# A change to a kernel

A Trainium2 kernel in raw Bass. Each change is traced through the code before it is run; then its result is given, and at the end why.

## The inputs

The reference program's inputs, by name, type and shape:

~~~text
x: float32 [16, 112, 256]
ctx_1024: float32 [16, 375, 256]
L0_xattn_Wq: float32 [256, 256]
L0_xattn_bq: float32 [256]
L0_xattn_Wk: float32 [256, 256]
L0_xattn_bk: float32 [256]
L0_xattn_Wv: float32 [256, 256]
L0_xattn_bv: float32 [256]
L0_ffn_w_router: float32 [256, 8]
L0_ffn_w_gating: float32 [256, 8]
L0_ffn_w_gate: float32 [8, 256, 1024]
L0_ffn_w_up: float32 [8, 256, 1024]
L0_ffn_w_down: float32 [8, 1024, 256]
~~~

## The kernel

This version passes the check below. Parts that the changes do not touch are left out, as marked.

~~~python
import concourse.bass as bass
from concourse import mybir
from contextlib import ExitStack
def xattn_ffn_kernel(nc, x, ctx, wq, bq, wk, bk, wv, bv, w_router, w_gating, w_gate, w_up, w_down, out):
    fp32, fp32r = mybir.dt.float32, mybir.dt.float32r
    ALU, ACT, AX = mybir.AluOpType, mybir.ActivationFunctionType, mybir.AxisListType
    B, TQ, D = x.shape
    TK = ctx.shape[1]
    E, _, F = w_gate.shape
    P = 128
    DK = D // P
    KT = 3
    KP = TK // KT
    SK = TK + TK % 2
    PAIRS = B // 2
    TP = 2 * TQ
    T = B * TQ
    CH = 4
    TC = T // CH
    BC = B // CH
    HALVES = 2
    FH = F // HALVES
    FT = FH // P
    STEPS = HALVES * CH * FT
    LAG = 2
    HS = 4
    EARLY = 2 * FT
    SCALE = float(D) ** -0.5
    EPS = 1e-5
    TEMP = 0.1
    DMA = 16
    x_v = x.rearrange("b q d -> q b d")
    out_v = out.rearrange("b q d -> q b d")
    ctx_v = ctx.rearrange("(n two) (p t) d -> n p two (t d)", two=2, t=KT)
# ... lines 35 to 37 left out
    cw_dram = nc.dram_tensor("cw_dram", (E, T), fp32).ap()
    es = ExitStack()
    with es:
        def sb(name, shape, dt=fp32):
            return es.enter_context(nc.sbuf_tensor(name, shape, dt))
        def sem(name):
            return es.enter_context(nc.semaphore(name))
        def at_least(engine, semaphore, count):
            if not isinstance(count, int) or count > 0:
                engine.wait_ge(semaphore, count)
        ident = sb("ident", [P, P])
        ones = sb("ones", [P, TQ])
        eps_c = sb("eps_c", [TQ, B])
# ... lines 51 to 69 left out
        h_in_lo = sb("h_in_lo", [P, DK, T], fp32r)
        w_raw = sb("w_raw", [P, 3, DK * FH])
        w_hi = sb("w_hi", [P, HALVES, 3, DK * FH], fp32r)
        w_lo = sb("w_lo", [P, HALVES, 3, DK * FH], fp32r)
        cn_hi, cn_lo = [w[0:KP, HALVES - 1, :, :].rearrange("p a n -> p (a n)")[:, 0:4 * KT * D]
                        .rearrange("p (s b t d) -> p s b t d", s=2, b=2, t=KT) for w in (w_hi, w_lo)]
        ct_hi = sb("ct_hi", [P, 2, DK, SK], fp32r)
        ct_lo = sb("ct_lo", [P, 2, DK, SK], fp32r)
        shared = sb("shared", [P, 4 * KT * D])
        ctx_nat = shared[0:KP, :].rearrange("p (s b n) -> p s b n", s=2, b=2)
        xt_hi = sb("xt_hi", [P, DK, TP], fp32r)
        xt_lo = sb("xt_lo", [P, DK, TP], fp32r)
        q_hi = sb("q_hi", [P, DK, TP], fp32r)
        q_lo = sb("q_lo", [P, DK, TP], fp32r)
        at_hi = sb("at_hi", [P, DK, TP], fp32r)
        at_lo = sb("at_lo", [P, DK, TP], fp32r)
        pt_hi = sb("pt_hi", [KP, 2, KT, TQ], fp32r)
        pt_lo = sb("pt_lo", [KP, 2, KT, TQ], fp32r)
        st_hi = sb("st_hi", [P, DK, TP], fp32r)
        st_lo = sb("st_lo", [P, DK, TP], fp32r)
# ... lines 90 to 104 left out
        lg_top = sb("lg_top", [TQ, B * 2])
        lg_sum = sb("lg_sum", [TQ, B * 2])
        cw = sb("cw", [TQ, B, E])
        cw_sum = sb("cw_sum", [TQ, B])
        cw_t = sb("cw_t", [TQ, E, B])
        cw_rows = sb("cw_rows", [P, TQ])
        cw_all = shared[:, 0:T]
        acc = sb("acc", [P, DK, T])
        acc_f = acc[:, :, :].rearrange("p k t -> p (k t)")
        ctx_raw = acc_f[0:KP, 0:2 * KT * D].rearrange("p (b n) -> p b n", b=2)
        at0 = 2 * KT * D
        xn = acc_f[0:TQ, at0:at0 + 2 * D].rearrange("p (b n) -> p b n", b=2)
        at0 += 2 * D
        probs = acc_f[0:TQ, at0:at0 + 2 * TK].rearrange("p (b n) -> p b n", b=2)
        at0 += 2 * TK
        mix = acc_f[0:TQ, at0:at0 + 2 * D].rearrange("p (b n) -> p b n", b=2)
        part = sb("part", [P, 2, DK, TC])
        part_f = part[:, :, :, :].rearrange("p s k t -> p (s k t)")
        q_prod = part_f[0:TQ, 5 * D:7 * D].rearrange("p (b n) -> p b n", b=2)
        xn2 = part_f[0:TQ, 0:2 * D].rearrange("p (b n) -> p b n", b=2)
# ... lines 125 to 133 left out
        ps = es.enter_context(nc.psum_tensor("ps", [P, 8, 512], fp32))
        ps_x = ps[:, 0, 0:DK * TP].rearrange("p (k t) -> p k t", k=DK)
        ps_c = ps[:, 1:3, 0:TK]
        ps_s = [ps[0:TQ, 3 + b, 0:SK] for b in range(2)]
        ps_p = [ps[0:KP, 5 + b, 0:KT * TQ].rearrange("p (t q) -> p t q", t=KT) for b in range(2)]
        ps_a = ps[0:TQ, 6, :].rearrange("p (b n) -> p b n", b=2)
        ps_at = ps[:, 6, 0:DK * TP].rearrange("p (k t) -> p k t", k=DK)
# ... lines 141 to 153 left out
        ps_y = [ps[0:TQ, 4 + 2 * i:6 + 2 * i, :] for i in range(2)]
        x_parts = [sem(f"x_part{i}") for i in range(4)]
        weights_in, biases_in, router_in = [sem("wq_in"), sem("wk_in")], sem("biases_in"), sem("router_in")
        wv_in, bv_in = sem("wv_in"), sem("bv_in")
        zeros_set, consts_set, lg_cleared = sem("zeros_set"), sem("consts_set"), sem("lg_cleared")
        wt_ready, wt_hi_done, wt_lo_done = sem("wt_ready"), sem("wt_hi_done"), sem("wt_lo_done")
        m_ready, m_hi_done, m_lo_done = sem("m_ready"), sem("m_hi_done"), sem("m_lo_done")
        b_hi_done, b_split_done, vb_ready, vb_summed, vb_done, q_bk_done = (
            sem(n) for n in ("b_hi_done", "b_split_done", "vb_ready", "vb_summed", "vb_done", "q_bk_done"))
        wv_hi_done, wv_lo_done = sem("wv_hi_done"), sem("wv_lo_done")
        xt_ready, ct_ready, q_ready = sem("xt_ready"), sem("ct_ready"), sem("q_ready")
        scores_ready, pt_ready, mix_ready = sem("scores_ready"), sem("pt_ready"), sem("mix_ready")
        at_ready, o_ready, x2t_ready, logits_ready = sem("at_ready"), sem("o_ready"), sem("x2t_ready"), sem("logits_ready")
        xt_hi_done, ct_hi_done, q_hi_done, probs_done = sem("xt_hi_done"), sem("ct_hi_done"), sem("q_hi_done"), sem("probs_done")
        pt_hi_done, mix_done, at_hi_done, st_hi_done = sem("pt_hi_done"), sem("mix_done"), sem("at_hi_done"), sem("st_hi_done")
        xt_lo_done, ct_lo_done, q_lo_done, pt_lo_done = sem("xt_lo_done"), sem("ct_lo_done"), sem("q_lo_done"), sem("pt_lo_done")
        at_lo_done, st_lo_done = sem("at_lo_done"), sem("st_lo_done")
        stats1_done, xn_done = sem("stats1_done"), sem("xn_done")
        stats2_done, xn2_done = sem("stats2_done"), sem("xn2_done")
        top_done, top_all_done, neg_top_done, mass_inverted = sem("top_done"), sem("top_all_done"), sem("neg_top_done"), sem("mass_inverted")
        x1_done, logits_done = sem("x1_done"), sem("logits_done")
        norm_step, bias1_done, bias2_done = sem("norm_step"), sem("bias1_done"), sem("bias2_done")
        bv_added, cn_hi_done, cn_lo_done = sem("bv_added"), sem("cn_hi_done"), sem("cn_lo_done")
        ctx_in, nat_in, h_in_done = sem("ctx_in"), sem("nat_in"), sem("h_in_done")
        cw_step, lg_exp, cw_ready, cw_rows_ready, cw_rows_done, cw_stored = (
            sem(n) for n in ("cw_step", "lg_exp", "cw_ready", "cw_rows_ready", "cw_rows_done", "cw_stored"))
        cw_in = [sem(f"cw_in{c}") for c in range(CH)]
        w_in, w_hi_begun, w_hi_done, w_done = sem("w_in"), sem("w_hi_begun"), sem("w_hi_done"), sem("w_done")
        gate_ready, up_ready, down_ready = sem("gate_ready"), sem("up_ready"), sem("down_ready")
        act_done, hid_done, hid_hi_done, hid_lo_done = sem("act_done"), sem("hid_done"), sem("hid_hi_done"), sem("hid_lo_done")
        part_done, acc_done = sem("part_done"), sem("acc_done")
        y_ready, y_done, end_ready, end_done, stored = (sem(n) for n in ("y_ready", "y_done", "end_ready", "end_done", "stored"))
        def inside(p):
            return not isinstance(p, int) or 0 <= p < PAIRS
        def three(w_high, w_low, m_high, m_low):
            return [(w_high, m_high), (w_high, m_low), (w_low, m_high)]
        def accumulate(dst, passes, first=True, last=True):
            for i, (w, m) in enumerate(passes):
                ins = nc.tensor.matmul(dst, w, m, start=first and i == 0, stop=last and i == len(passes) - 1)
            return ins
        def low(dst, src, high):
            return nc.vector.tensor_tensor(dst, src, high.bitcast(fp32), ALU.subtract)
        def half_weights(parts, half):
            gate = parts[:, half, 0, :].rearrange("p (k f) -> p k f", k=DK)
            up = parts[:, half, 1, :].rearrange("p (k f) -> p k f", k=DK)
            down = parts[:, half, 2, :].rearrange("p (t d) -> p t d", t=FT)
            return gate, up, down
        pieces = [(i, slice(j * 512, (j + 1) * 512)) for i in range(3) for j in range(DK * FH // 512)]
        block = es.enter_context(nc.Block())
        @block.sync
        def _(sp):
            for i, src in enumerate((wq, wk)):
                sp.dma_start(wqk_raw[i], src.rearrange("(k p) n -> p k n", p=P)).then_inc(weights_in[i], DMA)
            sp.dma_start(xs[:, 0:2, :], x_v[:, 0:2, :]).then_inc(x_parts[0], DMA)
            with nc.allow_non_contiguous_dma("a few short rows"):
                for i, src in enumerate((bq, bk)):
                    sp.dma_start(b_raw[:, i, :], src.rearrange("(k p) -> p k", p=P)).then_inc(biases_in, DMA)
            sp.dma_start(ctx_raw, ctx_v[0]).then_inc(ctx_in, DMA)
            sp.dma_start(xs[:, 2:4, :], x_v[:, 2:4, :]).then_inc(x_parts[1], DMA)
            sp.dma_start(bv_all, bv[None, :].broadcast_to((TQ, D))).then_inc(bv_in, DMA)
            sp.dma_start(wv_raw, wv.rearrange("(k p) n -> p k n", p=P)).then_inc(wv_in, DMA)
            with nc.allow_non_contiguous_dma("a few short rows"):
                for i, src in enumerate((w_router, w_gating)):
                    sp.dma_start(wr_raw[:, :, i * E:(i + 1) * E], src.rearrange("(k p) n -> p k n", p=P)).then_inc(router_in, DMA)
            sp.dma_start(xs[:, 4:8, :], x_v[:, 4:8, :]).then_inc(x_parts[2], DMA)
            def load_ctx(p):
                sp.wait_ge(ct_ready, 2 * p)
                sp.dma_start(ctx_raw, ctx_v[p]).then_inc(ctx_in, DMA)
            def load_nat(p):
                at_least(sp, nat_in, DMA * p)
                at_least(sp, cn_lo_done, 2 * (p - 1))
                sp.dma_start(ctx_nat[:, bass.ds(p % 2, 1)], ctx_v[p].rearrange("p (s b) n -> p s b n", s=1)).then_inc(nat_in, DMA)
            def keep_input(p):
                sp.wait_ge(st_hi_done, p + 1)
                sp.wait_ge(st_lo_done, p + 1)
                sp.dma_start(h_in_hi[:, :, bass.ds(p * TP, TP)].bitcast(fp32), st_hi[:, :, :].bitcast(fp32)).then_inc(h_in_done, DMA)
                sp.dma_start(h_in_lo[:, :, bass.ds(p * TP, TP)].bitcast(fp32), st_lo[:, :, :].bitcast(fp32)).then_inc(h_in_done, DMA)
            def load_weights(e, half):
                at_least(sp, w_done, 2 * e + half)
                for i, v in enumerate((gate_v, up_v)):
                    sp.dma_start(w_raw[:, i, :].rearrange("p (k f) -> p k f", k=DK), v[e, half]).then_inc(w_in, DMA)
                sp.dma_start(w_raw[:, 2, :].rearrange("p (t d) -> p t d", t=FT), down_v[e, half]).then_inc(w_in, DMA)
            def load_cw(e, c):
                sp.dma_start(cw_all[:, c * TC:(c + 1) * TC],
                             cw_dram[e, c * TC:(c + 1) * TC][None, :].broadcast_to((P, TC))).then_inc(cw_in[c], DMA)
            load_nat(0)
            sp.dma_start(xs[:, 8:B, :], x_v[:, 8:B, :]).then_inc(x_parts[3], DMA)
            load_ctx(1)
            load_nat(1)
            load_weights(0, 0)
            load_ctx(2)
            load_nat(2)
            load_ctx(3)
            load_nat(3)
            with sp.Fori(2, PAIRS - 2) as p:
                load_ctx(p + 2)
                load_nat(p + 2)
                keep_input(p - 2)
            load_weights(0, 1)
            for p in range(PAIRS - 4, PAIRS):
                keep_input(p)
            sp.wait_ge(cw_rows_done, 1)
            sp.dma_start(cw_dram.rearrange("e (b t) -> (e b) t", t=TQ), cw_rows[:, :]).then_inc(cw_stored, DMA)
            sp.wait_ge(cw_stored, DMA)
            for c in range(CH):
                load_cw(0, c)
            with sp.Fori(0, E - 1) as e:
                load_weights(e + 1, 0)
                load_weights(e + 1, 1)
# ... lines 263 to 272 left out
            sp.wait_ge(stored, DMA * (CH + 1))
        @block.gpsimd
        def _(pool):
            nc.gpsimd.memset(ident[:], 0.0).then_inc(zeros_set, 1)
            nc.gpsimd.memset(eps_c[:], EPS)
            nc.gpsimd.memset(power_c[:], -0.5)
            nc.gpsimd.memset(zero_c[:], 0.0)
            nc.gpsimd.memset(ones[:], 1.0)
            if SK > TK:
                for t in (ct_hi, ct_lo):
                    nc.gpsimd.memset(t[:, :, :, TK:SK].bitcast(fp32), 0.0)
            pool.wait_ge(zeros_set, 1)
            nc.gpsimd.affine_select(out=ident[:], in_=ident[:], compare_op=ALU.not_equal, fill=1.0, base=0,
                                    pattern=[[-1, P]], channel_multiplier=1).then_inc(consts_set, 1)
            pool.wait_ge(consts_set, 1)
            def norm_terms(mv, var, root, shift, bias, n, steps, done):
                nc.gpsimd.tensor_tensor(var, mv[:, :, 1], eps_c[:, 0:n], ALU.add).then_inc(norm_step, 1)
                pool.wait_ge(norm_step, steps + 1)
                nc.gpsimd.tensor_tensor(root, var, power_c[:, 0:n], ALU.pow).then_inc(norm_step, 1)
                pool.wait_ge(norm_step, steps + 2)
                nc.gpsimd.tensor_tensor(shift, mv[:, :, 0], root, ALU.mult).then_inc(norm_step, 1)
                pool.wait_ge(norm_step, steps + 3)
                nc.gpsimd.tensor_tensor(bias, zero_c[:, 0:n], shift, ALU.subtract).then_inc(done, 1)
            def norm2_terms(p, steps):
                pool.wait_ge(stats2_done, p + 1)
                norm_terms(mv2[:], var2[:], rstd2[:], shift2[:], bias2[:], 2, steps, bias2_done)
            def low_ctx(p):
                for b in range(2):
                    pool.wait_ge(cn_hi_done, 2 * p + b + 1)
                    nc.gpsimd.tensor_tensor(cn_lo[:, bass.ds(p % 2, 1), b, :, :], ctx_nat[:, bass.ds(p % 2, 1), b, :].rearrange("p s (t d) -> p s t d", t=KT),
                                            cn_hi[:, bass.ds(p % 2, 1), b, :, :].bitcast(fp32), ALU.subtract).then_inc(cn_lo_done, 1)
            def add_bv(p):
                pool.wait_ge(xn_done, p + 1)
                for b in range(2):
                    rows = xs[:, bass.ds(2 * p + b, 1), :]
                    ins = nc.gpsimd.tensor_tensor(rows, rows, bv_all[:, None, :], ALU.add)
                ins.then_inc(bv_added, 1)
            def low_weights(e, half, some=pieces):
                n = 2 * e + half
                pool.wait_ge(w_hi_done if some[-1] == pieces[-1] else w_hi_begun, n + 1)
                for i, s in some:
                    ins = nc.gpsimd.tensor_tensor(w_lo[:, half, i, s], w_raw[:, i, s], w_hi[:, half, i, s].bitcast(fp32), ALU.subtract)
                if some[-1] == pieces[-1]:
                    ins.then_inc(w_done, 1)
            def pair(p):
                if inside(p - 2):
                    norm2_terms(p - 2, 3 * (p + 2))
                if inside(p + 1):
                    add_bv(p + 1)
                if inside(p):
                    low_ctx(p)
            def norm1_terms(i, rows, stats):
                pool.wait_ge(stats1_done, stats)
                norm_terms(mv1[:, rows], var1[:, rows], rstd1[:, rows], shift1[:, rows], bias1[:, rows],
                           rows.stop - rows.start, 3 * i, bias1_done)
            norm1_terms(0, slice(0, 2), 1)
            norm1_terms(1, slice(2, 4), 2)
            norm1_terms(2, slice(4, 8), 4)
            pool.wait_ge(bv_in, DMA)
            add_bv(0)
            pair(0)
            low_weights(0, 0, pieces[:3])
            pair(1)
            norm1_terms(3, slice(8, B), 6)
            norm2_terms(0, 12)
            low_weights(0, 0, pieces[3:])
            add_bv(3)
            low_ctx(2)
            with pool.Fori(3, PAIRS - 2) as p:
                pair(p)
            for p in range(PAIRS - 2, PAIRS + 2):
                pair(p)
            def add_part(k, c):
                pool.wait_ge(part_done, k + 1)
                at_least(pool, acc_done, k - 2 * CH + 1)
                a = acc[:, :, c * TC:(c + 1) * TC]
                nc.gpsimd.tensor_tensor(a, a, part[:, c % 2, :, :], ALU.add).then_inc(acc_done, 1)
            def expert(e, first=False, last=False):
                if not first:
                    add_part(2 * CH * e - 1, CH - 1)
                low_weights(e, 1)
                if not first:
                    for c in range(CH):
                        add_part(2 * CH * e + c, c)
                if not last:
                    low_weights(e + 1, 0)
                for c in range(CH - 1):
                    add_part(2 * CH * e + CH + c, c)
# ... lines 361 to 365 left out
        def _(sc):
            def norm1(p):
                for b in range(2):
                    i = bass.ds(2 * p + b, 1)
                    ins = nc.scalar.activation(xn[:, b, :], xs[:, i, :], ACT.Identity, bias=bias1[:, i], scale=rstd1[:, i])
                ins.then_inc(xn_done, 1)
            def norm2(p):
                sc.wait_ge(bias2_done, p + 1)
                for b in range(2):
                    ins = nc.scalar.activation(xn2[:, b, :], xs[:, bass.ds(2 * p + b, 1), :], ACT.Identity,
                                               bias=bias2[:, b:b + 1], scale=rstd2[:, b:b + 1])
                ins.then_inc(xn2_done, 1)
            def xt_high(p):
                sc.wait_ge(xt_ready, p + 1)
                nc.scalar.copy(xt_hi[:], ps_x).then_inc(xt_hi_done, 1)
            def ct_high(p, b):
                sc.wait_ge(ct_ready, 2 * p + b + 1)
                nc.scalar.copy(ct_hi[:, b, :, 0:TK], ps_c).then_inc(ct_hi_done, 1)
            def q_high(p):
                sc.wait_ge(q_ready, p + 1)
                for j in range(DK):
                    ins = nc.scalar.activation(q_hi[:, j, :], ps_x[:, j, :], ACT.Identity, bias=qbias[:, j:j + 1])
                ins.then_inc(q_hi_done, 1)
            def exponentials(p):
                sc.wait_ge(neg_top_done, p + 1)
                for b in range(2):
                    nc.scalar.activation(probs[:, b, :], ps_s[b][:, 0:TK], ACT.Exp, bias=neg_top[:, b:b + 1],
                                         accum_out=mass[:, b:b + 1]).then_inc(probs_done, 1)
            def pt_high(p, b):
                sc.wait_ge(pt_ready, 2 * p + b + 1)
                nc.scalar.copy(pt_hi[:, b, :, :], ps_p[b]).then_inc(pt_hi_done, 1)
            def normalise(p):
                sc.wait_ge(mix_ready, p + 1)
                sc.wait_ge(mass_inverted, p + 1)
                for b in range(2):
                    ins = nc.scalar.activation(mix[:, b, :], ps_a[:, b, :], ACT.Identity, scale=inv_mass[:, b:b + 1])
                ins.then_inc(mix_done, 1)
            def at_high(p):
                sc.wait_ge(at_ready, p + 1)
                nc.scalar.copy(at_hi[:], ps_at).then_inc(at_hi_done, 1)
            def st_high(p):
                sc.wait_ge(x2t_ready, p + 1)
                at_least(sc, h_in_done, 2 * DMA * p)
                nc.scalar.copy(st_hi[:], ps_x2).then_inc(st_hi_done, 1)
            def cn_high(p):
                sc.wait_ge(nat_in, DMA * (p + 1))
                at_least(sc, mix_ready, p - 1)
                for b in range(2):
                    nc.scalar.copy(cn_hi[:, bass.ds(p % 2, 1), b, :, :],
                                   ctx_nat[:, bass.ds(p % 2, 1), b, :].rearrange("p s (t d) -> p s t d", t=KT)).then_inc(cn_hi_done, 1)
            def high_weights(e, half, some=pieces):
                n = 2 * e + half
                sc.wait_ge(w_in, 3 * DMA * (n + 1))
                at_least(sc, down_ready, CH * (n - 1))
                for i, s in some:
                    ins = nc.scalar.copy(w_hi[:, half, i, s], w_raw[:, i, s])
                ins.then_inc(w_hi_done if some[-1] == pieces[-1] else w_hi_begun, 1)
            def activate(e, s):
                n = STEPS * e + s
                sc.wait_ge(gate_ready, n + 1)
                at_least(sc, hid_done, n - 1)
                nc.scalar.activation(act[:, s % 2, :], ps_g[s % 2], ACT.Silu).then_inc(act_done, 1)
                sc.wait_ge(hid_done, n + 1)
                nc.scalar.copy(hs[:, 0, s % HS, :], hid[:, s % 2, :]).then_inc(hid_hi_done, 1)
# ... lines 430 to 446 left out
            sc.wait_ge(router_in, 2 * DMA)
            nc.scalar.copy(wr_hi[:], wr_raw[:]).then_inc(wv_hi_done, 1)
            def pair(p):
                if inside(p - 1):
                    pt_high(p - 1, 0)
                if inside(p + 1):
                    xt_high(p + 1)
                if inside(p - 1):
                    pt_high(p - 1, 1)
                second = isinstance(p, int) and p == 1
                if inside(p) and not second:
                    cn_high(p)
                if inside(p + 1):
                    ct_high(p + 1, 0)
                if second:
                    cn_high(p)
                if inside(p - 2):
                    norm2(p - 2)
                if inside(p - 1):
                    normalise(p - 1)
                if inside(p + 1):
                    ct_high(p + 1, 1)
                else:
                    exponentials(p)
                if inside(p - 1):
                    at_high(p - 1)
                if inside(p - 2):
                    st_high(p - 2)
                if inside(p + 1):
                    exponentials(p)
                if inside(p - 1) and not inside(p - 2):
                    high_weights(0, 0, pieces[3:])
                if not inside(p + 1):
                    activate(0, 0)
                if inside(p + 1):
                    q_high(p + 1)
                if not inside(p + 1):
                    activate(0, 1)
                if inside(p + 2):
                    sc.wait_ge(bias1_done, 4 if inside(p - 2) else 3)
                    sc.wait_ge(q_bk_done, p + 2)
                    norm1(p + 2)
            pair(0)
            high_weights(0, 0, pieces[:3])
            pair(1)
            with sc.Fori(2, PAIRS - 2) as p:
                pair(p)
            for p in range(PAIRS - 2, PAIRS):
                pair(p)
            last_pair = PAIRS - 1
            pt_high(last_pair, 0)
            pt_high(last_pair, 1)
# ... lines 499 to 514 left out
            def expert(e, first=False, last=False):
                for s in range(EARLY if first else 0, STEPS):
                    if s == (EARLY if first else LAG):
                        high_weights(e, 1)
                    if s == STEPS // 2 + LAG and not last:
                        high_weights(e + 1, 0)
                    activate(e, s)
# ... lines 522 to 526 left out
        def _(ve):
            def stats1(first, end):
                for b in range(first, end):
                    nc.vector.bn_stats(bn1[:, b, :], xs[:, b, :])
                nc.vector.drain()
                for b in range(first, end):
                    ins = nc.vector.bn_aggr(mv1[:, b, :], bn1[:, b, :])
                ins.then_inc(stats1_done, 1)
            def xt_low(p):
                ve.wait_ge(xt_hi_done, p + 1)
                low(xt_lo[:], ps_x, xt_hi[:]).then_inc(xt_lo_done, 1)
            def ct_low(p, b):
                ve.wait_ge(ct_hi_done, 2 * p + b + 1)
                low(ct_lo[:, b, :, 0:TK], ps_c, ct_hi[:, b, :, 0:TK]).then_inc(ct_lo_done, 1)
            def q_low(p):
                ve.wait_ge(q_hi_done, p + 1)
                for j in range(DK):
                    ins = nc.vector.scalar_tensor_tensor(q_lo[:, j, :], ps_x[:, j, :], qbias[:, j:j + 1],
                                                         q_hi[:, j, :].bitcast(fp32), ALU.add, ALU.subtract)
                ins.then_inc(q_lo_done, 1)
            def times_bk(p):
                nc.vector.drain()
                for b in range(2):
                    ins = nc.vector.tensor_tensor_reduce(q_prod[:, b, :], xn[:, b, :], v_row[:], 1.0, 0.0, ALU.mult, ALU.add,
                                                         accum_out=q_bk[:, b:b + 1])
                ins.then_inc(q_bk_done, 1)
# ... lines 553 to 562 left out
            def pt_low(p, b):
                ve.wait_ge(pt_hi_done, 2 * p + b + 1)
                low(pt_lo[:, b, :, :], ps_p[b], pt_hi[:, b, :, :]).then_inc(pt_lo_done, 1)
            def invert_mass(p):
                ve.wait_ge(probs_done, 2 * p + 2)
                nc.vector.reciprocal(inv_mass[:], mass[:]).then_inc(mass_inverted, 1)
            def at_low(p):
                ve.wait_ge(at_hi_done, p + 1)
                low(at_lo[:], ps_at, at_hi[:]).then_inc(at_lo_done, 1)
            def st_low(p):
                ve.wait_ge(st_hi_done, p + 1)
                low(st_lo[:], ps_x2, st_hi[:]).then_inc(st_lo_done, 1)
            def residual1(p):
                ve.wait_ge(o_ready, p + 1)
                ve.wait_ge(bv_added, p + 1)
                rows = xs[:, bass.ds(2 * p, 2), :]
                nc.vector.tensor_tensor(rows, rows, ps_o, ALU.add).then_inc(x1_done, 1)
            def stats2(p):
                nc.vector.drain()
                for b in range(2):
                    ins = nc.vector.bn_stats(bn2[:, b, :], xs[:, bass.ds(2 * p + b, 1), :])
                nc.vector.drain()
                for b in range(2):
                    ins = nc.vector.bn_aggr(mv2[:, b, :], bn2[:, b, :])
                ins.then_inc(stats2_done, 1)
            def keep_logits(p):
                ve.wait_ge(logits_ready, p + 1)
                nc.vector.tensor_copy(logits[:, bass.ds(2 * p, 2), :], ps_l).then_inc(logits_done, 1)
            def hidden(e, s):
                n = STEPS * e + s
                ve.wait_ge(act_done, n + 1)
                ve.wait_ge(up_ready, n + 1)
                at_least(ve, hid_hi_done, n - 1)
                nc.vector.tensor_tensor(hid[:, s % 2, :], act[:, s % 2, :], ps_u[s % 2], ALU.mult).then_inc(hid_done, 1)
                ve.wait_ge(hid_hi_done, n + 1)
                low(hs[:, 1, s % HS, :], hid[:, s % 2, :], hs[:, 0, s % HS, :]).then_inc(hid_lo_done, 1)
# ... lines 599 to 628 left out
            ct_low(0, 1)
            def pair(p):
                if inside(p - 1):
                    invert_mass(p - 1)
                    pt_low(p - 1, 0)
                    pt_low(p - 1, 1)
                if inside(p + 1):
                    xt_low(p + 1)
                if inside(p + 1):
                    ct_low(p + 1, 0)
                maxima(p)
                if inside(p + 1):
                    times_bk(p + 1)
                if inside(p - 1) and not inside(p - 2):
                    stats1(12, B)
                if inside(p - 1):
                    at_low(p - 1)
                if inside(p - 2):
                    st_low(p - 2)
                if inside(p + 1):
                    ct_low(p + 1, 1)
                else:
                    hidden(0, 0)
                    hidden(0, 1)
                if inside(p + 1):
                    q_low(p + 1)
                if inside(p - 1):
                    residual1(p - 1)
                if inside(p - 1) and inside(p + 1):
                    stats2(p - 1)
                if inside(p - 2):
                    keep_logits(p - 2)
# ... lines 661 to 689 left out
            lv = logits[:, :, :].rearrange("p b (two e) -> p (b two) e", two=2)
            ve.wait_ge(logits_done, PAIRS)
            nc.vector.tensor_reduce(lg_top[:], lv, AX.X, ALU.max).then_inc(cw_step, 1)
            ve.wait_ge(cw_step, 1)
# ... lines 694 to 716 left out
            def expert(e, first=False, last=False):
                for s in range(EARLY if first else 0, STEPS + (LAG if last else 0)):
# ... lines 719 to 721 left out
                    if turn is not None and not (last and s > STEPS):
# ... lines 723 to 726 left out
                        fresh = first and 0 <= i < CH
                        if not fresh:
                            at_least(ve, acc_done, k - 2 - CH + 1)
                        dst = acc[:, :, c * TC:(c + 1) * TC] if fresh else part[:, c % 2, :, :]
                        nc.vector.tensor_tensor(dst, ps_d[c % 2], cw_all[:, None, c * TC:(c + 1) * TC].broadcast_to((P, DK, TC)),
                                                ALU.mult).then_inc(part_done, 1)
                    if last and s > STEPS // 2 and s % FT == 0:
                        residual2((s - STEPS // 2) // FT - 1)
            def residual2(n):
                c = (n - 1) % CH
                ve.wait_ge(y_ready, n + 1)
                rows = xs[:, c * BC:(c + 1) * BC, :].rearrange("p (k b) d -> p k (b d)", k=DK)
                nc.vector.tensor_tensor(rows, rows, ps_y[c % 2], ALU.add).then_inc(y_done, 1)
            def residual_end(j):
                ve.wait_ge(end_ready, j + 1)
                for i in range(BC // 2):
                    b = B - BC + j * BC // 2 + i
                    ins = nc.vector.scalar_tensor_tensor(xs[:, b, :], ps_y[1][:, j, i * D:(i + 1) * D], cw_t[:, E - 1, b:b + 1],
                                                         xs[:, b, :], ALU.mult, ALU.add)
                ins.then_inc(end_done, 1)
            expert(0, first=True)
            with ve.Fori(1, E - 1) as e:
                expert(e)
            expert(E - 1, last=True)
            ve.wait_ge(y_done, CH)
            for j in range(2):
                residual_end(j)
        @block.tensor
        def _(pe):
            def transpose_norm(p):
                pe.wait_ge(xn_done, p + 1)
                at_least(pe, q_lo_done, p)
                for b in range(2):
                    for k in range(DK):
                        ins = nc.tensor.transpose(ps_x[:, k, b * TQ:(b + 1) * TQ], xn[:, b, k * P:(k + 1) * P], ident[0:TQ, 0:TQ])
                ins.then_inc(xt_ready, 1)
            def transpose_ctx(p, b):
                pe.wait_ge(ctx_in, DMA * (p + 1))
                at_least(pe, ct_lo_done, 2 * p + b)
                for k in range(DK):
                    for t in range(KT):
                        at = t * D + k * P
                        ins = nc.tensor.transpose(ps_c[:, k, t * KP:(t + 1) * KP], ctx_raw[:, b, at:at + P], ident[0:KP, 0:KP])
                ins.then_inc(ct_ready, 1)
            def queries(p):
                pe.wait_ge(xt_lo_done, p + 1)
                for j in range(DK):
                    cols = slice(j * P, (j + 1) * P)
                    ins = accumulate(ps_x[:, j, :], [t for k in range(DK) for t in
                                                     three(m_hi[:, k, cols], m_lo[:, k, cols], xt_hi[:, k, :], xt_lo[:, k, :])])
                ins.then_inc(q_ready, 1)
            def scores(p, b):
                if b == 0:
                    pe.wait_ge(q_lo_done, p + 1)
                pe.wait_ge(ct_lo_done, 2 * p + b + 1)
                rows = slice(b * TQ, (b + 1) * TQ)
                accumulate(ps_s[b], [t for k in range(DK) for t in
                                     three(q_hi[:, k, rows], q_lo[:, k, rows], ct_hi[:, b, k, :], ct_lo[:, b, k, :])]).then_inc(scores_ready, 1)
            def transpose_probs(p, b):
                pe.wait_ge(probs_done, 2 * p + b + 1)
                if b == 1:
                    at_least(pe, x1_done, p)
                for t in range(KT):
                    ins = nc.tensor.transpose(ps_p[b][:, t, :], probs[:, b, t * KP:(t + 1) * KP], ident[0:TQ, 0:TQ])
                ins.then_inc(pt_ready, 1)
            def mix_ctx(p):
                pe.wait_ge(pt_lo_done, 2 * p + 2)
                pe.wait_ge(cn_lo_done, 2 * p + 2)
                for b in range(2):
                    ins = accumulate(ps_a[:, b, :], [x for t in range(KT) for x in
                                                     three(pt_hi[:, b, t, :], pt_lo[:, b, t, :], cn_hi[:, p % 2, b, t, :], cn_lo[:, p % 2, b, t, :])])
                ins.then_inc(mix_ready, 1)
            def transpose_mix(p):
                pe.wait_ge(mix_done, p + 1)
                for b in range(2):
                    for k in range(DK):
                        ins = nc.tensor.transpose(ps_at[:, k, b * TQ:(b + 1) * TQ], mix[:, b, k * P:(k + 1) * P], ident[0:TQ, 0:TQ])
                ins.then_inc(at_ready, 1)
            def values(p):
                pe.wait_ge(at_lo_done, p + 1)
                for b in range(2):
                    rows = slice(b * TQ, (b + 1) * TQ)
                    ins = accumulate(ps_o[:, b, :], [t for k in range(DK) for t in
                                                     three(at_hi[:, k, rows], at_lo[:, k, rows], wv_hi[:, k, :], wv_lo[:, k, :])])
                ins.then_inc(o_ready, 1)
            def transpose_norm2(p):
                pe.wait_ge(xn2_done, p + 1)
                at_least(pe, logits_done, p)
                for b in range(2):
                    for k in range(DK):
                        ins = nc.tensor.transpose(ps_x2[:, k, b * TQ:(b + 1) * TQ], xn2[:, b, k * P:(k + 1) * P], ident[0:TQ, 0:TQ])
                ins.then_inc(x2t_ready, 1)
            def route(p):
                pe.wait_ge(st_lo_done, p + 1)
                for b in range(2):
                    rows = slice(b * TQ, (b + 1) * TQ)
                    ins = accumulate(ps_l[:, b, :], [t for k in range(DK) for t in
                                                     three(st_hi[:, k, rows], st_lo[:, k, rows], wr_hi[:, k, :], wr_lo[:, k, :])])
                ins.then_inc(logits_ready, 1)
            def keep_busy(n):
                for _ in range(n):
                    nc.tensor.matmul(ps_idle, lg_f[:, 0:TQ], lg_f, start=True, stop=True)
            pe.wait_ge(lg_cleared, 1)
            keep_busy(3)
            pe.wait_ge(consts_set, 1)
            for i in range(2):
                pe.wait_ge(weights_in[i], DMA)
                for et in range(DK):
                    for k in range(DK):
                        ins = nc.tensor.transpose(ps_wt[i][:, et, k * P:(k + 1) * P], wqk_raw[i][:, k, et * P:(et + 1) * P], ident[:])
                ins.then_inc(wt_ready, 1)
            keep_busy(2)
            pe.wait_ge(wt_lo_done, 2)
            for it in range(DK):
                cols = slice(it * P, (it + 1) * P)
                ins = accumulate(ps_m[:, it, :], [t for et in range(DK) for t in
                                                  three(wqt_hi[:, et, cols], wqt_lo[:, et, cols], wkt_hi[:, et, :], wkt_lo[:, et, :])])
            ins.then_inc(m_ready, 1)
            transpose_norm(0)
            transpose_ctx(0, 0)
            pe.wait_ge(b_split_done, 1)
            accumulate(ps_v, [t for et in range(DK) for t in
                              three(bk_cols[:, et, 0, :], bk_cols[:, et, 1, :], wqt_hi[:, et, :], wqt_lo[:, et, :])])
            for j in range(DK):
                cols = slice(j * P, (j + 1) * P)
                accumulate(ps_b[:, j, :], [(w[:, et, cols], b_split[:, 0, et, :]) for et in range(DK) for w in (wkt_hi, wkt_lo)])
            accumulate(ps_c0, [(ones[:], bqk_prod[:, et:et + 1]) for et in range(DK)]).then_inc(vb_ready, 1)
            pe.wait_ge(m_lo_done, 1)
            queries(0)
            transpose_ctx(0, 1)
            def pair(p):
                if inside(p - 1):
                    transpose_probs(p - 1, 0)
                else:
                    scores(p, 0)
                if inside(p + 1):
                    transpose_norm(p + 1)
                if inside(p - 1):
                    transpose_probs(p - 1, 1)
                    scores(p, 0)
                else:
                    scores(p, 1)
                if inside(p + 1):
                    transpose_ctx(p + 1, 0)
                if inside(p - 1):
                    scores(p, 1)
                    mix_ctx(p - 1)
                if not inside(p + 1):
                    gate_up(0, 0, first=True)
                if inside(p + 1):
                    transpose_ctx(p + 1, 1)
                if inside(p - 2):
                    transpose_norm2(p - 2)
                if inside(p - 1):
                    transpose_mix(p - 1)
                if inside(p + 1):
                    queries(p + 1)
                if not inside(p + 1):
                    pe.wait_ge(probs_done, 2 * PAIRS - 1)
                    gate_up(0, 1)
                if inside(p - 1):
                    if not inside(p - 2):
                        pe.wait_ge(wv_lo_done, 2)
                    values(p - 1)
                if inside(p - 2):
                    route(p - 2)
            def gate_up(e, s, first=False):
                n = STEPS * e + s
                half, c, f = s // (CH * FT), s // FT % CH, s % FT
                gate_hi, up_hi, _ = half_weights(w_hi, half)
                gate_lo, up_lo, _ = half_weights(w_lo, half)
                cols, toks = slice(f * P, (f + 1) * P), slice(c * TC, (c + 1) * TC)
                if s % (CH * FT) == 0:
                    pe.wait_ge(w_done, 2 * e + half + 1)
                if first and half == 0 and f == 0:
                    pe.wait_ge(h_in_done, 2 * DMA * PAIRS // CH * (c + 1))
                if first and s == EARLY:
                    pe.wait_ge(cw_rows_done, 1)
                at_least(pe, act_done, n - 1)
                accumulate(ps_g[s % 2], [t for k in range(DK) for t in
                                         three(gate_hi[:, k, cols], gate_lo[:, k, cols], h_in_hi[:, k, toks], h_in_lo[:, k, toks])]
                           ).then_inc(gate_ready, 1)
                at_least(pe, hid_done, n - 1)
                accumulate(ps_u[s % 2], [t for k in range(DK) for t in
                                         three(up_hi[:, k, cols], up_lo[:, k, cols], h_in_hi[:, k, toks], h_in_lo[:, k, toks])]
                           ).then_inc(up_ready, 1)
# ... lines 913 to 928 left out
            def down_rows(tiles):
                _, _, down_hi = half_weights(w_hi, HALVES - 1)
                _, _, down_lo = half_weights(w_lo, HALVES - 1)
                pe.wait_ge(hid_lo_done, STEPS * E - FT + tiles[-1] + 1)
                if tiles[0] == 0:
                    pe.wait_ge(part_done, 2 * CH * E - 2)
                    pe.wait_ge(y_done, CH - 1)
                for j in range(BC // 2):
                    for f in tiles:
                        slot = (STEPS - FT + f) % HS
                        for i in range(2):
                            toks = slice((2 * j + i) * TQ, (2 * j + i + 1) * TQ)
                            ins = accumulate(ps_y[1][:, j, i * D:(i + 1) * D],
                                             three(hs[:, 0, slot, toks], hs[:, 1, slot, toks], down_hi[:, f, :], down_lo[:, f, :]),
                                             first=f == 0 and i == 0, last=f == FT - 1 and i == 1)
                    if tiles[-1] == FT - 1:
                        ins.then_inc(end_ready, 1)
            def sum_rows(n):
                c = (n - 1) % CH
                pe.wait_ge(acc_done, 2 * CH * E - 2 * CH + n)
                for j in range(BC):
                    b, bank, at = c * BC + j, j * D // 512, j * D % 512
                    for d in range(DK):
                        ins = nc.tensor.transpose(ps_y[c % 2][:, bank, at + d * P:at + (d + 1) * P], acc[:, d, b * TQ:(b + 1) * TQ], ident[:])
                ins.then_inc(y_ready, 1)
            def expert(e, first=False, last=False):
                for s in range(EARLY if first else 0, STEPS):
                    gate_up(e, s, first)
                    if last and s - LAG >= STEPS - FT:
                        down_rows([s - LAG - STEPS + FT])
                    else:
                        down(e, s - LAG, last)
                    if last and s > STEPS // 2 and s % FT == 0:
                        sum_rows((s - STEPS // 2) // FT - 1)
                if last:
                    sum_rows(CH - 1)
                    down_rows(range(FT - LAG, FT))
            pair(0)
            pair(1)
            with pe.Fori(2, PAIRS - 2) as p:
                pair(p)
            for p in range(PAIRS - 2, PAIRS):
                pair(p)
            last_pair = PAIRS - 1
            transpose_probs(last_pair, 0)
            gate_up(0, 2)
            transpose_probs(last_pair, 1)
            pe.wait_ge(probs_done, 2 * PAIRS)
            pe.wait_ge(pt_lo_done, 2 * PAIRS - 1)
            down(0, 0)
            mix_ctx(last_pair)
            down(0, 1)
# ... lines 981 to 992 left out
            gate_up(0, 7)
            pe.wait_ge(logits_done, PAIRS)
            down(0, 4)
            pe.wait_ge(cw_ready, 1)
            pe.wait_ge(act_done, EARLY - 1)
            nc.tensor.transpose(ps_cw, cw_t[:, :, :].rearrange("p e b -> p (e b)"), ident[0:TQ, 0:TQ]).then_inc(cw_rows_ready, 1)
            down(0, 5)
            expert(0, first=True)
            with pe.Fori(1, E - 1) as e:
                expert(e)
            expert(E - 1, last=True)
_INS = ['x', 'ctx_1024', 'L0_xattn_Wq', 'L0_xattn_bq', 'L0_xattn_Wk', 'L0_xattn_bk', 'L0_xattn_Wv', 'L0_xattn_bv',
        'L0_ffn_w_router', 'L0_ffn_w_gating', 'L0_ffn_w_gate', 'L0_ffn_w_up', 'L0_ffn_w_down']
def kernel(**inputs):
# ... lines 1007 to 1012 left out
    for name in _INS:
        a = _np.ascontiguousarray(inputs[name])
        arrays[f"in_{name}"] = a
        args.append(nc.dram_tensor(f"in_{name}", a.shape, _mybir.dt.from_np(a.dtype), kind="ExternalInput").ap())
    shape = tuple(inputs['x'].shape)
    args.append(nc.dram_tensor("out_dram", shape, _mybir.dt.from_np(_np.dtype('float32')), kind="ExternalOutput").ap())
# ... lines 1019 to 1021 left out
~~~

## The check

Each version is built for the chip and then run in the instruction-level simulator with its race detector on. The run must end, and the outputs must be finite and agree with the reference within bounds. A version can fail by a data race, a semaphore race, a deadlock, NaN or inf, wrong values, a read of memory that it has not written, or a refusal by the build. The simulator fills memory that was never written with NaN and refuses most reads of bytes that still belong to an earlier tile. The race detector takes semaphore waits and drains, with what follows from them, as order. Queue order serves between TensorE's matmuls and transposes, except in the row-tile case below; on another engine it does not order a compute instruction's write after an earlier compute instruction's read, whatever the distance. It also counts as data races, when nothing orders them, two engines on one PSUM bank and 32-partition quadrant, reads included; two matmuls from different row tiles of one tiling mode into one bank and quadrant; and two Pool instructions in which different Q7 cores both read or both write the same 16 partitions, the cores being counted from each operand's start partition. A wait on an engine's compute instruction covers its earlier compute instructions. Most reads of SBUF or PSUM bytes last written under another tensor's name are refused, padding included.

## Change 1, to the kernel above

~~~diff
--- before.py
+++ after.py
@@ -76,7 +76,7 @@
         ct_hi = sb("ct_hi", [P, 2, DK, SK], fp32r)
         ct_lo = sb("ct_lo", [P, 2, DK, SK], fp32r)
         shared = sb("shared", [P, 4 * KT * D])
-        ctx_nat = shared[0:KP, :].rearrange("p (s b n) -> p s b n", s=2, b=2)
+        ctx_raw = shared[0:KP, :].rearrange("p (s b n) -> p s b n", s=2, b=2)
         xt_hi = sb("xt_hi", [P, DK, TP], fp32r)
         xt_lo = sb("xt_lo", [P, DK, TP], fp32r)
         q_hi = sb("q_hi", [P, DK, TP], fp32r)
@@ -111,8 +111,7 @@
         cw_all = shared[:, 0:T]
         acc = sb("acc", [P, DK, T])
         acc_f = acc[:, :, :].rearrange("p k t -> p (k t)")
-        ctx_raw = acc_f[0:KP, 0:2 * KT * D].rearrange("p (b n) -> p b n", b=2)
-        at0 = 2 * KT * D
+        at0 = 0
         xn = acc_f[0:TQ, at0:at0 + 2 * D].rearrange("p (b n) -> p b n", b=2)
         at0 += 2 * D
         probs = acc_f[0:TQ, at0:at0 + 2 * TK].rearrange("p (b n) -> p b n", b=2)
@@ -174,7 +173,7 @@
         x1_done, logits_done = sem("x1_done"), sem("logits_done")
         norm_step, bias1_done, bias2_done = sem("norm_step"), sem("bias1_done"), sem("bias2_done")
         bv_added, cn_hi_done, cn_lo_done = sem("bv_added"), sem("cn_hi_done"), sem("cn_lo_done")
-        ctx_in, nat_in, h_in_done = sem("ctx_in"), sem("nat_in"), sem("h_in_done")
+        ctx_in, h_in_done = sem("ctx_in"), sem("h_in_done")
         cw_step, lg_exp, cw_ready, cw_rows_ready, cw_rows_done, cw_stored = (
             sem(n) for n in ("cw_step", "lg_exp", "cw_ready", "cw_rows_ready", "cw_rows_done", "cw_stored"))
         cw_in = [sem(f"cw_in{c}") for c in range(CH)]
@@ -208,7 +207,7 @@
             with nc.allow_non_contiguous_dma("a few short rows"):
                 for i, src in enumerate((bq, bk)):
                     sp.dma_start(b_raw[:, i, :], src.rearrange("(k p) -> p k", p=P)).then_inc(biases_in, DMA)
-            sp.dma_start(ctx_raw, ctx_v[0]).then_inc(ctx_in, DMA)
+            sp.dma_start(ctx_raw[:, 0], ctx_v[0]).then_inc(ctx_in, DMA)
             sp.dma_start(xs[:, 2:4, :], x_v[:, 2:4, :]).then_inc(x_parts[1], DMA)
             sp.dma_start(bv_all, bv[None, :].broadcast_to((TQ, D))).then_inc(bv_in, DMA)
             sp.dma_start(wv_raw, wv.rearrange("(k p) n -> p k n", p=P)).then_inc(wv_in, DMA)
@@ -217,12 +216,10 @@
                     sp.dma_start(wr_raw[:, :, i * E:(i + 1) * E], src.rearrange("(k p) n -> p k n", p=P)).then_inc(router_in, DMA)
             sp.dma_start(xs[:, 4:8, :], x_v[:, 4:8, :]).then_inc(x_parts[2], DMA)
             def load_ctx(p):
-                sp.wait_ge(ct_ready, 2 * p)
-                sp.dma_start(ctx_raw, ctx_v[p]).then_inc(ctx_in, DMA)
-            def load_nat(p):
-                at_least(sp, nat_in, DMA * p)
+                sp.wait_ge(ctx_in, DMA * p)
+                at_least(sp, ct_ready, 2 * (p - 1))
                 at_least(sp, cn_lo_done, 2 * (p - 1))
-                sp.dma_start(ctx_nat[:, bass.ds(p % 2, 1)], ctx_v[p].rearrange("p (s b) n -> p s b n", s=1)).then_inc(nat_in, DMA)
+                sp.dma_start(ctx_raw[:, bass.ds(p % 2, 1)], ctx_v[p].rearrange("p (s b) n -> p s b n", s=1)).then_inc(ctx_in, DMA)
             def keep_input(p):
                 sp.wait_ge(st_hi_done, p + 1)
                 sp.wait_ge(st_lo_done, p + 1)
@@ -236,18 +233,13 @@
             def load_cw(e, c):
                 sp.dma_start(cw_all[:, c * TC:(c + 1) * TC],
                              cw_dram[e, c * TC:(c + 1) * TC][None, :].broadcast_to((P, TC))).then_inc(cw_in[c], DMA)
-            load_nat(0)
+            load_ctx(1)
             sp.dma_start(xs[:, 8:B, :], x_v[:, 8:B, :]).then_inc(x_parts[3], DMA)
-            load_ctx(1)
-            load_nat(1)
             load_weights(0, 0)
             load_ctx(2)
-            load_nat(2)
             load_ctx(3)
-            load_nat(3)
             with sp.Fori(2, PAIRS - 2) as p:
                 load_ctx(p + 2)
-                load_nat(p + 2)
                 keep_input(p - 2)
             load_weights(0, 1)
             for p in range(PAIRS - 4, PAIRS):
@@ -299,7 +291,7 @@
             def low_ctx(p):
                 for b in range(2):
                     pool.wait_ge(cn_hi_done, 2 * p + b + 1)
-                    nc.gpsimd.tensor_tensor(cn_lo[:, bass.ds(p % 2, 1), b, :, :], ctx_nat[:, bass.ds(p % 2, 1), b, :].rearrange("p s (t d) -> p s t d", t=KT),
+                    nc.gpsimd.tensor_tensor(cn_lo[:, bass.ds(p % 2, 1), b, :, :], ctx_raw[:, bass.ds(p % 2, 1), b, :].rearrange("p s (t d) -> p s t d", t=KT),
                                             cn_hi[:, bass.ds(p % 2, 1), b, :, :].bitcast(fp32), ALU.subtract).then_inc(cn_lo_done, 1)
             def add_bv(p):
                 pool.wait_ge(xn_done, p + 1)
@@ -317,10 +309,10 @@
             def pair(p):
                 if inside(p - 2):
                     norm2_terms(p - 2, 3 * (p + 2))
-                if inside(p + 1):
-                    add_bv(p + 1)
                 if inside(p):
                     low_ctx(p)
+                if inside(p + 1):
+                    add_bv(p + 1)
             def norm1_terms(i, rows, stats):
                 pool.wait_ge(stats1_done, stats)
                 norm_terms(mv1[:, rows], var1[:, rows], rstd1[:, rows], shift1[:, rows], bias1[:, rows],
@@ -408,11 +400,11 @@
                 at_least(sc, h_in_done, 2 * DMA * p)
                 nc.scalar.copy(st_hi[:], ps_x2).then_inc(st_hi_done, 1)
             def cn_high(p):
-                sc.wait_ge(nat_in, DMA * (p + 1))
+                sc.wait_ge(ctx_in, DMA * (p + 1))
                 at_least(sc, mix_ready, p - 1)
                 for b in range(2):
                     nc.scalar.copy(cn_hi[:, bass.ds(p % 2, 1), b, :, :],
-                                   ctx_nat[:, bass.ds(p % 2, 1), b, :].rearrange("p s (t d) -> p s t d", t=KT)).then_inc(cn_hi_done, 1)
+                                   ctx_raw[:, bass.ds(p % 2, 1), b, :].rearrange("p s (t d) -> p s t d", t=KT)).then_inc(cn_hi_done, 1)
             def high_weights(e, half, some=pieces):
                 n = 2 * e + half
                 sc.wait_ge(w_in, 3 * DMA * (n + 1))
@@ -453,13 +445,9 @@
                     xt_high(p + 1)
                 if inside(p - 1):
                     pt_high(p - 1, 1)
-                second = isinstance(p, int) and p == 1
-                if inside(p) and not second:
-                    cn_high(p)
+                cn_high(p)
                 if inside(p + 1):
                     ct_high(p + 1, 0)
-                if second:
-                    cn_high(p)
                 if inside(p - 2):
                     norm2(p - 2)
                 if inside(p - 1):
@@ -760,13 +748,13 @@
                     for k in range(DK):
                         ins = nc.tensor.transpose(ps_x[:, k, b * TQ:(b + 1) * TQ], xn[:, b, k * P:(k + 1) * P], ident[0:TQ, 0:TQ])
                 ins.then_inc(xt_ready, 1)
-            def transpose_ctx(p, b):
+            def transpose_ctx(p, b, slot):
                 pe.wait_ge(ctx_in, DMA * (p + 1))
                 at_least(pe, ct_lo_done, 2 * p + b)
                 for k in range(DK):
                     for t in range(KT):
                         at = t * D + k * P
-                        ins = nc.tensor.transpose(ps_c[:, k, t * KP:(t + 1) * KP], ctx_raw[:, b, at:at + P], ident[0:KP, 0:KP])
+                        ins = nc.tensor.transpose(ps_c[:, k, t * KP:(t + 1) * KP], ctx_raw[:, slot, b, at:at + P], ident[0:KP, 0:KP])
                 ins.then_inc(ct_ready, 1)
             def queries(p):
                 pe.wait_ge(xt_lo_done, p + 1)
@@ -843,7 +831,7 @@
                                                   three(wqt_hi[:, et, cols], wqt_lo[:, et, cols], wkt_hi[:, et, :], wkt_lo[:, et, :])])
             ins.then_inc(m_ready, 1)
             transpose_norm(0)
-            transpose_ctx(0, 0)
+            transpose_ctx(0, 0, 0)
             pe.wait_ge(b_split_done, 1)
             accumulate(ps_v, [t for et in range(DK) for t in
                               three(bk_cols[:, et, 0, :], bk_cols[:, et, 1, :], wqt_hi[:, et, :], wqt_lo[:, et, :])])
@@ -853,8 +841,8 @@
             accumulate(ps_c0, [(ones[:], bqk_prod[:, et:et + 1]) for et in range(DK)]).then_inc(vb_ready, 1)
             pe.wait_ge(m_lo_done, 1)
             queries(0)
-            transpose_ctx(0, 1)
-            def pair(p):
+            transpose_ctx(0, 1, 0)
+            def pair(p, slot):
                 if inside(p - 1):
                     transpose_probs(p - 1, 0)
                 else:
@@ -867,14 +855,14 @@
                 else:
                     scores(p, 1)
                 if inside(p + 1):
-                    transpose_ctx(p + 1, 0)
+                    transpose_ctx(p + 1, 0, 1 - slot)
                 if inside(p - 1):
                     scores(p, 1)
                     mix_ctx(p - 1)
                 if not inside(p + 1):
                     gate_up(0, 0, first=True)
                 if inside(p + 1):
-                    transpose_ctx(p + 1, 1)
+                    transpose_ctx(p + 1, 1, 1 - slot)
                 if inside(p - 2):
                     transpose_norm2(p - 2)
                 if inside(p - 1):
@@ -963,12 +951,13 @@
                 if last:
                     sum_rows(CH - 1)
                     down_rows(range(FT - LAG, FT))
-            pair(0)
-            pair(1)
-            with pe.Fori(2, PAIRS - 2) as p:
-                pair(p)
+            pair(0, 0)
+            pair(1, 1)
+            with pe.Fori(1, PAIRS // 2 - 1) as n:
+                pair(2 * n, 0)
+                pair(2 * n + 1, 1)
             for p in range(PAIRS - 2, PAIRS):
-                pair(p)
+                pair(p, p % 2)
             last_pair = PAIRS - 1
             transpose_probs(last_pair, 0)
             gate_up(0, 2)
~~~

### Trace

**Step 1. The hunks in order.**
- `ctx_nat` in `shared` is renamed `ctx_raw`, shape [KP, 2, 2, KT*D].
- The old `ctx_raw` in `acc_f` goes. `at0` starts at 0, so `xn`, `probs` and `mix` move down by 2*KT*D elements.
- Semaphore `nat_in` goes.
- SP: pair 0 is loaded into `ctx_raw[:, 0]`. `load_nat` goes, and `load_ctx(p)` waits on `ctx_in`, `ct_ready` and `cn_lo_done`. The prologue order changes, and the loop loses one load.
- Pool: `low_ctx` reads `ctx_raw`. In `pair`, `low_ctx(p)` precedes `add_bv(p + 1)`.
- ACT: `cn_high` waits `ctx_in`, and always comes before `ct_high(p + 1, 0)`.
- PE: `transpose_ctx` and `pair` take a static slot. The loop runs over n with two pairs per trip.

**Step 2. Shapes.** `ps_c = ps[:, 1:3, 0:TK]` is indexed by k, so DK = 2 and D = 256. `x_parts` and `stats1(12, B)` with `expert` and `cw_rows` fit B = 16, hence PAIRS = 8. `gate_up(0, 7)` before `expert(0, first=True)` fits EARLY = 8, FT = 4. With TQ = 112, T = 1792 and TC = 448. `shared` holds 3072 floats per partition and `acc_f` 3584. No allocation grows.

**Step 3. Can a load overwrite a slot still being read?** `load_ctx(p)` fills slot p % 2, last held by pair p-2. PE reads end with `ct_ready` at 2(p-2)+2 = 2(p-1), which `at_least(sp, ct_ready, 2 * (p - 1))` requires. Pool reads end with `cn_lo_done` at 2(p-1), also required. ACT reads in `cn_high(p-2)` precede both `low_ctx` waits on `cn_hi_done`, so they follow from `cn_lo_done`. For p = 2 the numbers are 2 and 2, for p = 5 they are 8 and 8, for p = 7 they are 12 and 12. All three readers are covered.

**Step 4. Is `ctx_in` ambiguous?** Two DMAs in flight on one semaphore could meet a threshold early, as the Trainium skill's DMA page warns. Here `sp.wait_ge(ctx_in, DMA * p)` sits before each issue: load 1 waits 16, load 2 waits 32, load 7 waits 112. One load is in flight at a time, so `DMA * (p + 1)` on ACT and PE means exactly loads 0 to p.

**Step 5. PE slots.** The prologue uses `transpose_ctx(0, 0, 0)` and `(0, 1, 0)`: pair 0, slot 0. `pair(0, 0)` transposes pair 1 from slot 1; `pair(1, 1)` pair 2 from slot 0. The loop has n = 1, 2: `pair(2, 0)`, `pair(3, 1)`, `pair(4, 0)`, `pair(5, 1)`. Then `pair(6, 0)` transposes pair 7 from slot 1, and `pair(7, 1)` none. Each agrees with `p % 2` in the load. The operand `ctx_raw[:, slot, b, at:at + P]` is [KP, 128] at partition 0, as before. `mix_ctx(p - 1)` gets 2n-1 and 2n, and its `p % 2` gives 1 and 0: still right.

**Step 6. Deadlock in the first trips?** SP: `load_ctx(1)` needs only load 0. `load_weights(0, 0)` follows with no positive wait. `load_ctx(2)` needs `cn_lo_done` 2, i.e. Pool `low_ctx(0)`. Pool reaches it after `norm1_terms` for `stats1_done` 4, `bv_in` and `add_bv(0)`; none needs load 2. It needs ACT `cn_high(0)`, which within ACT `pair(0)` follows only `xt_high(1)` and waits `ctx_in` 16.

`load_ctx(3)` needs `low_ctx(1)`. Pool first does `low_weights(0, 0, pieces[:3])`, fed by ACT after `pair(0)` and by `load_weights(0, 0)`, issued earlier. ACT `cn_high(1)` now precedes `ct_high(2, 0)`; it needs `ctx_in` 32 and no `mix_ready`. So it runs even earlier than before.

**Step 7. A middle trip and the last.** ACT `pair(4)`: `cn_high(4)` needs load 4 and `mix_ready` 3. Load 4 is SP trip p = 2, needing `low_ctx(2)`; that comes after Pool's `add_bv(3)`, which needs ACT `norm1(3)` at the end of `pair(1)`. `mix_ctx(2)` is in PE `pair(3)`, after `transpose_ctx(4, 0)`, which needs load 4 as well. No edge returns to ACT `pair(4)`. SP `keep_input(1)` follows load 5, which needs `low_ctx(3)`; `st_high(2)` in ACT `pair(4)` needs that `keep_input`, and `cn_high(3)` is a pair earlier. Load 7 at p = 5 needs `low_ctx(5)`, while its first use is in PE `pair(6)`. No cycle appears.

**Step 8. Pool reorder.** `add_bv` still runs for 0, 1, 2, 3 and then 4 to 7 in sequence. Its reader `residual1(p)` waits `bv_added` p+1. `low_ctx(p)` waits on ACT `pair(p)`, whose earlier work does not need `add_bv(p + 1)`. Both start at partition 0, so each Q7 core stays on its own 16 partitions.

**Step 9. `cn_hi` and `cn_lo`.** `at_least(sc, mix_ready, p - 1)` still orders `cn_high(p)` after `mix_ctx(p - 2)`, which itself waited on `cn_lo_done`, hence after Pool's read. Unaffected.

**Step 10. Moved views in `acc`.** `xn` is now 0 to 512, and `probs` and `mix` follow; the top end falls. The first FFN writes into `acc` (`fresh`) cover 0 to 448 and 1792 to 2240 for c = 0, so `xn` is in their way. Each multiplies by `cw_all`, loaded only after `sp.wait_ge(cw_rows_done, 1)`, behind the PE transpose of `cw_t`, behind all PE reads of `xn`, `probs` and `mix`. DVE's own read of `xn` in `times_bk(7)` precedes `q_lo(7)`, and PE waited `q_lo_done` 8. The wait on `cw_in` that carries this into `expert` is in left-out lines, as before. ACT and PE write or read the views under tensor `acc` throughout.

**Step 11. `cw_all` over `shared`.** PE now reads `shared` too. Its last read is in `pair(6)`, before the `ps_cw` transpose that leads to `cw_rows_done`. Closed for `load_cw(0, c)`.

**Step 12. What did the removed wait protect?** The old `load_ctx(1)` held SP at `ct_ready` 2, ahead of `load_nat(1)` and `load_weights(0, 0)`. Now slot 1 of `shared` and `w_raw` can be written while PE is still transposing `wqk_raw`. If `wqk_raw` or another early view lay in `w_raw` or in `shared` from 1536 up, that would be a race. The definitions of `wqk_raw`, `wv_raw` and `bv_all` are left out. The free room in `part_f` between 2*D and 5*D just fits `wv_raw` plus `bv_all`, which hints at elsewhere for two of them. No printed line shows a conflict; this stays a residual risk.

**Step 13. Weighing.** The printed reads and writes are all ordered. The riskiest new access is the DMA into a slot shared by PE, ACT and Pool; `at_least(sp, ct_ready, 2 * (p - 1))` with `at_least(sp, cn_lo_done, 2 * (p - 1))` closes it. The forecast is a pass, with a data race through an unprinted early alias as the main alternative.

Verdict before the run: it passes the check (chance of passing: 77 in 100).

### Result

The version passed the check.

## Why change 1 passed

A near version was refused by the build:

~~~text
AssertionError: a register-held lhsT / LDWEIGHTS address is not supported with float32 operands
  line 742, in xattn_ffn_kernel: @block.tensor
  line 958, in _: pair(p)
  line 859, in pair: transpose_ctx(p + 1, 0)
  line 758, in transpose_ctx: ins = nc.tensor.transpose(ps_c[:, k, t * KP:(t + 1) * KP], tile, ident[0:KP, 0:KP])
~~~

From that version to this one (the hunks that bear on the fault; one other is left out):

~~~diff
--- before.py
+++ after.py
@@ -749,5 +749,5 @@
                         ins = nc.tensor.transpose(ps_x[:, k, b * TQ:(b + 1) * TQ], xn[:, b, k * P:(k + 1) * P], ident[0:TQ, 0:TQ])
                 ins.then_inc(xt_ready, 1)
-            def transpose_ctx(p, b):
+            def transpose_ctx(p, b, slot):
                 pe.wait_ge(ctx_in, DMA * (p + 1))
                 at_least(pe, ct_lo_done, 2 * p + b)
@@ -755,6 +755,5 @@
                     for t in range(KT):
                         at = t * D + k * P
-                        tile = ctx_raw[:, bass.ds(p % 2, 1), b, at:at + P].rearrange("p s n -> p (s n)")
-                        ins = nc.tensor.transpose(ps_c[:, k, t * KP:(t + 1) * KP], tile, ident[0:KP, 0:KP])
+                        ins = nc.tensor.transpose(ps_c[:, k, t * KP:(t + 1) * KP], ctx_raw[:, slot, b, at:at + P], ident[0:KP, 0:KP])
                 ins.then_inc(ct_ready, 1)
             def queries(p):
@@ -843,6 +842,6 @@
             pe.wait_ge(m_lo_done, 1)
             queries(0)
-            transpose_ctx(0, 1)
-            def pair(p):
+            transpose_ctx(0, 1, 0)
+            def pair(p, slot):
                 if inside(p - 1):
                     transpose_probs(p - 1, 0)
@@ -857,5 +856,5 @@
                     scores(p, 1)
                 if inside(p + 1):
-                    transpose_ctx(p + 1, 0)
+                    transpose_ctx(p + 1, 0, 1 - slot)
                 if inside(p - 1):
                     scores(p, 1)
@@ -864,5 +863,5 @@
                     gate_up(0, 0, first=True)
                 if inside(p + 1):
-                    transpose_ctx(p + 1, 1)
+                    transpose_ctx(p + 1, 1, 1 - slot)
                 if inside(p - 2):
                     transpose_norm2(p - 2)
@@ -953,10 +952,11 @@
                     sum_rows(CH - 1)
                     down_rows(range(FT - LAG, FT))
-            pair(0)
-            pair(1)
-            with pe.Fori(2, PAIRS - 2) as p:
-                pair(p)
+            pair(0, 0)
+            pair(1, 1)
+            with pe.Fori(1, PAIRS // 2 - 1) as n:
+                pair(2 * n, 0)
+                pair(2 * n + 1, 1)
             for p in range(PAIRS - 2, PAIRS):
-                pair(p)
+                pair(p, p % 2)
             last_pair = PAIRS - 1
             transpose_probs(last_pair, 0)
~~~

The place most open to breaking is the stationary operand of `transpose_ctx`. The context now alternates between two slots of `ctx_raw`, so PE must pick a slot inside a hardware loop.

The near version picked it with `bass.ds(p % 2, 1)`. Under `pe.Fori(2, PAIRS - 2)` that `p` is a register, and the build stopped at `pair(p)`, `transpose_ctx(p + 1, 0)`: "a register-held lhsT / LDWEIGHTS address is not supported with float32 operands". The transposed data is the lhsT, because a transpose is `in.T @ identity`. The rule comes from the message; the Trainium skill does not say it.

Here the loop runs over pairs of pairs: `pair(2 * n, 0)` and `pair(2 * n + 1, 1)`. `slot` is a Python integer, so `ctx_raw[:, slot, b, at:at + P]` has a fixed address. Trips n = 1, 2 give pairs 2 to 5, whose next contexts 3, 4, 5, 6 are read from slots 1, 0, 1, 0, matching the load's `p % 2`.

`mix_ctx` keeps a register in `cn_hi[:, p % 2, b, t, :]`, but as the moving operand; its lhsT, `pt_hi[:, b, t, :]`, is fixed.

Slot reuse is ordered by the `ct_ready` and `cn_lo_done` waits in `load_ctx`, and `sp.wait_ge(ctx_in, DMA * p)` keeps one load in flight.

The trace in hindsight. The forecast was right. Steps 3 and 4 decided slot reuse and the `ctx_in` count, and step 5 the slot parity. Step 5 checked the operand's values and shape, but never asked whether PE may take its lhsT address from a register, which is why `slot` is static; the legality risk therefore stayed unnamed. The pass settles step 12's doubt in the simulator: no race arose from the early loads. Step 10 leaned on left-out lines for the last pair and the `cw_in` wait, and steps 10 and 11 for the instruction that raises `cw_rows_done`; step 12's placing of `wv_raw` and `bv_all` was a guess.

To carry over. When a buffer read by fp32 PE transposes becomes double-buffered inside a hardware loop, check that the lhsT's slot is a build-time integer, and that the unrolled trips give the same slot as the load's modulo.
